# A change to a kernel

A Trainium2 kernel in raw Bass. Each change is traced through the code before it is run; then its result is given, and at the end why.

## The inputs

The reference program's inputs, by name, type and shape:

~~~text
x: float32 [6250, 512]
src: int32 [100000]
dst: int32 [100000]
L0_gnn_W_self1: float32 [512, 512]
L0_gnn_W_neigh1: float32 [512, 512]
L0_gnn_b1: float32 [512]
L0_gnn_W_self2: float32 [512, 512]
L0_gnn_W_neigh2: float32 [512, 512]
L0_gnn_b2: float32 [512]
L0_ffn_Wg: float32 [512, 8]
L0_ffn_W1: float32 [8, 512, 512]
L0_ffn_b1: float32 [8, 512]
L0_ffn_W2: float32 [8, 512, 512]
L0_ffn_b2: float32 [8, 512]
L0_ffn_gamma: float32 [8, 512]
L0_ffn_beta: float32 [8, 512]
~~~

## The kernel

This version passes the check below. Parts that the changes do not touch are left out, as marked.

~~~python
from contextlib import ExitStack
import numpy as np
import concourse.bass as bass
from concourse import mybir
F32 = mybir.dt.float32
F32R = mybir.dt.float32r
I32 = mybir.dt.int32
U32 = mybir.dt.uint32
ALU = mybir.AluOpType
ACT = mybir.ActivationFunctionType
AX = mybir.AxisListType
P = 128
N, D, E = 6250, 512, 100000
NE = 8
KC = D // P
NT = -(-N // P)
LAST = N - P
EPS = 1e-5
ST = 17
RING = 6
EB, EP = 7, 112
ET = EB * EP
ETP = ET + ST
FAR = 1.0e6
CHUNKS = {0: 6, 6: 6, 12: 5}
SELW = 3
LN_ROWS = 4
LN_CH = -(-N // (P * LN_ROWS))
WSPLIT_AT = (6, 10)
REGION = (NT + 1) * P
YT = 2 * NT + NE + 1
TQ = YT + 1
CB = 7
def start_of(g):
    return min(g * P, LAST)
def build(nc, x, src, dst, w_self1, w_neigh1, b1, w_self2, w_neigh2, b2, Wg, W1, eb1, W2, eb2, gamma, beta, out):
    xn_d = nc.dram_tensor("xn_scratch", (N, D), F32, kind="Internal").ap()
    h1_d = nc.dram_tensor("h1_scratch", (N, D), F32, kind="Internal").ap()
    x2_d = nc.dram_tensor("x2_scratch", (N, D), F32, kind="Internal").ap()
    disp_d = nc.dram_tensor("dispatch_scratch", (NE * REGION, D), F32, kind="Internal").ap()
    y_d = nc.dram_tensor("expert_out_scratch", (YT * P, D), F32, kind="Internal").ap()
    with ExitStack() as ctx:
        def sem(name):
            return ctx.enter_context(nc.semaphore(name))
        def sbc(c, name, shape, dt=F32):
            return c.enter_context(nc.sbuf_tensor(name, shape, dt))
        def sb(name, shape, dt=F32):
            return sbc(ctx, name, shape, dt)
# ... lines 49 to 52 left out
        srcT = sb("srcT", [P, ETP], I32)
# ... lines 54 to 57 left out
        zero2 = sb("zero2", [2, P], F32R)
        zero_row = sb("zero_row", [2, D], F32R)
        one2 = sb("one2", [2, P], F32R)
        ones_col = sb("ones_col", [P, 2], F32R)
# ... lines 62 to 80 left out
        wg_s = sb("wg_s", [P, KC, NE])
# ... lines 82 to 179 left out
        with ExitStack() as c4:
            c_y = sbc(c4, "c_y", [P, CB, 2, D])
            c_x = sbc(c4, "c_x", [P, CB, D])
            c_t = sbc(c4, "c_t", [P, CB, D])
            c_idx = sbc(c4, "c_idx", [P, CB, 2], I32)
        ps = ctx.enter_context(nc.psum_tensor("ps", [P, 8, 512], F32))
        agg_p, deg_p, aT_p, sT_p, dense_p, xT_p, lg_p, pre_p = (ps[:, i, :] for i in range(8))
        mxT_p, mh_p, mhT_p, my_p = (ps[:, i, :] for i in range(4))
        s_const = sem("s_const")
        s_constv = sem("s_constv")
        s_ln_in = [sem(f"s_ln_in{i}") for i in range(3)]
        s_ln_st = sem("s_ln_st")
        s_ln_mv = sem("s_ln_mv")
# ... lines 193 to 220 left out
        L = [{n: sem(f"s{l + 1}_{n}") for n in names if (n[:4] != "rdeg" if l else n not in
# ... lines 222 to 224 left out
        L_rows = [s_rows + [sem(f"s{l + 1}_rows_loop")] for l in range(2)]
# ... lines 226 to 228 left out
        M = {n: sem(f"m_{n}") for n in ("x xT xHi xLo h relu hT hHi hLo y bst mv std r b norm gam out "
# ... lines 230 to 236 left out
        CONST, CONSTV = 16, 11
        TAB_DONE = 21
        CNT_DONE = 28
        block = ctx.enter_context(nc.Block())
        def value(eng, cell, top):
            return eng.value_load(cell, min_val=0, max_val=top)
        def all_tiles(eng):
            return eng.value_load(tab_tiles[0:1, NE:NE + 1], min_val=2 * NT, max_val=YT - 1)
        def last_but_one(eng):
            return eng.value_load(tab_end[0:1, 0:1], min_val=2 * NT - 2, max_val=YT - 3)
        def weights_hi(act, n, par):
            act.wait_ge(s_raw, n * 32 + 32)
            for m in range(2):
                act.activation(wts[par][:, m, 0], w_raw[:, m], ACT.Copy).then_inc(s_whi, 1)
        def weights_lo(dve, n, par):
            for m in range(2):
                dve.wait_ge(s_whi, n * 2 + m + 1)
                dve.tensor_tensor(wts[par][:, m, 1], w_raw[:, m], wts[par][:, m, 0].bitcast(F32),
                                  ALU.subtract).then_inc(s_wlo, 1)
        def alone(eng, semaphore, v):
            eng.wait_ge(semaphore, v)
            eng.sem_inc(s_passed, 1)
        def within(v, top):
            return v if isinstance(v, int) else v.with_bounds(min_val=0, max_val=top)
        def layer(eng, step, hooks, opening=None, tail=None):
            back = max([d for fs in hooks.values() for _, d in fs] + [0])
            def tile(g):
                at = (lambda t, i: t[0:1, i:i + 1]) if isinstance(g, int) else (lambda t, i: t[0:1, bass.ds(i, 1)])
                x0 = value(eng, at(tab_extra, g), NT * ET)
                x1 = value(eng, at(tab_extra, g + 1), NT * ET)
                t0 = value(eng, at(tab_first, g), ET)
                if opening:
                    opening(g, x0 + g * ST)
                for k in range(ST + 1):
                    for f, d in hooks.get(k, []):
                        if not isinstance(g, int) or g >= d:
                            f(g - d)
                    if k < ST:
                        step(k, g, x0 + (g * ST + k), None, t0 + k)
                with eng.If_lt(eng.to_reg(x0), eng.to_reg(x1)):
                    with eng.Fori(x0, x1) as x:
                        step(ST, g, x + (g + 1) * ST, x, within(t0 + ST + (x - x0), ETP - 1))
                if tail:
                    tail(g)
            for g in range(back + 1):
                tile(g)
            with eng.Fori(back + 1, NT) as g:
                tile(g)
            for g in range(NT, NT + back):
                for k in sorted(hooks):
                    for f, d in hooks[k]:
                        if g - d < NT:
                            f(g - d)
        def ring(k):
            return k % RING if k < ST else RING - 1
        def free_at(k, i):
            if k >= ST:
                return i + RING
            if k >= RING:
                return i + 1
            return i + (RING - k + min(k - (ST % RING - 1), 0))
        def rows_at(t, n):
            return t[start_of(n):start_of(n) + P, :] if isinstance(n, int) else t[bass.ds(n * P, P), :]
        @block.sync
        def _(sp):
            def load_chunk(c):
                r0 = min(c * P * LN_ROWS, N - P * LN_ROWS)
                sp.dma_start(ln_in[c % 3][:], x[r0:r0 + P * LN_ROWS, :].rearrange("(p j) d -> p j d", p=P)) \
                    .then_inc(s_ln_in[c % 3], 16)
            def store_chunk(c):
                r0 = min(c * P * LN_ROWS, N - P * LN_ROWS)
                sp.wait_ge(s_ln_out, c + 1)
                if c == LN_CH - 1:
                    sp.wait_ge(s_xn, 16 * c)
                sp.dma_start(xn_d[r0:r0 + P * LN_ROWS, :].rearrange("(p j) d -> p j d", p=P),
                             ln_out[c % 3][:]).then_inc(s_xn, 16)
            def load_set(n, wa, wb, ba, bb):
                if not (isinstance(n, int) and n == 0):
                    sp.wait_ge(s_wset, n)
                sp.dma_start(w_raw[:, 0], wa.rearrange("(k p) n -> p k n", p=P)).then_inc(s_raw, 16)
                sp.dma_start(w_raw[:, 1], wb.rearrange("(k p) n -> p k n", p=P)).then_inc(s_raw, 16)
                for j, b in enumerate((ba, bb)):
                    sp.dma_start(bias_raw[:, j, :], b.to_broadcast([2, D])).then_inc(s_brow, 16)
# ... lines 320 to 342 left out
            for l, own, res_d, res in ((0, xn_d, h1_d, h_t), (1, h1_d, x2_d, x2_t)):
                S = L[l]
# ... lines 345 to 349 left out
                def load_tile(n):
                    if not (isinstance(n, int) and n == 0):
                        alone(sp, S["selfT"], n)
                        sp.wait_ge(S["self"], n * 16)
                    elif l == 1:
                        sp.wait_ge(L[0]["selfT"], NT)
                    sp.dma_start(self_t[:], rows_at(own, n)).then_inc(S["self"], 16)
                    if l == 1:
                        if not (isinstance(n, int) and n == 0):
                            sp.wait_ge(S["res"], n)
                            sp.wait_ge(S["xt"], n * 16)
                        sp.dma_start(x_t[:], rows_at(x, n)).then_inc(S["xt"], 16)
                def store_tile(n):
                    sp.wait_ge(S["res"], n + 1)
                    if isinstance(n, int):
                        sp.wait_ge(S["store"], 16 * n)
                    sp.dma_start(rows_at(res_d, n), res[:]).then_inc(S["store"], 16)
# ... lines 367 to 380 left out
            def load_x(q):
                row = value(sp, tab_row[0:1, q:q + 1] if isinstance(q, int) else tab_row[0:1, bass.ds(q, 1)],
                            NE * REGION - P)
                if not (isinstance(q, int) and q == 0):
                    sp.wait_ge(M["xT"], q)
                sp.dma_start(m_x[:], disp_d[bass.ds(row, P), :]).then_inc(M["x"], 16)
            def store_y(q):
                alone(sp, M["out"], q + 2)
                sp.dma_start(y_d[q * P:(q + 1) * P, :] if isinstance(q, int) else y_d[bass.ds(q * P, P), :],
                             m_y[:]).then_inc(M["store"], 16)
# ... lines 391 to 402 left out
            def combine_loads(a):
                for j in range(CB):
                    n = a * CB + j
                    if not (isinstance(a, int) and a == 0):
                        alone(sp, s_ct, n - CB + 1)
                        alone(sp, s_cx[j], 16 * a)
                    sp.dma_start(c_x[:, j, :], rows_at(x2_d, n)).then_inc(s_cx[j], 16)
            def combine_stores(a):
                for j in range(CB):
                    n = a * CB + j
                    sp.wait_ge(s_cacc, n + 1)
                    if isinstance(n, int) and n == NT - 1:
                        sp.wait_ge(s_out, 16 * n)
                    sp.dma_start(rows_at(out, n), c_t[:, j, :]).then_inc(s_out, 16)
# ... lines 417 to 425 left out
        def _(pool):
            k = [0]
            def did(ins, wait=False):
                k[0] += 1
                ins.then_inc(s_const, 1)
                if wait:
                    pool.wait_ge(s_const, k[0])
# ... lines 433 to 486 left out
            for l, rows_d in ((0, xn_d), (1, h1_d)):
                S = L[l]
# ... lines 489 to 493 left out
                    pool.iota(ti_i[:], pattern=[[0, NE], [P, NT]], base=0, channel_multiplier=0).then_inc(s_const2, 1)
                    pool.iota(tq_i[:], pattern=[[1, TQ]], base=0, channel_multiplier=0).then_inc(s_const2, 1)
                def gather(k, g, i, x, t):
                    if k in CHUNKS:
                        alone(pool, S["lo"], i + CHUNKS[k])
                        alone(pool, S["idx"], g * len(CHUNKS) + (list(CHUNKS).index(k) + 1))
                    if k == ST:
                        alone(pool, S["lo"], i + ST)
                        pool.tensor_copy(idx[:, k:k + 1], srcT[:, bass.ds(t, 1)]).then_inc(S["idxx"], 1)
                        alone(pool, S["idxx"], x + 1)
                    pool.indirect_dma_start(
                        rows[:, k, :], None, rows_d,
                        bass.IndirectOffsetOnAxis(ap=idx[:, k:k + 1], axis=0)).then_inc(L_rows[l][k], 16)
                def scatter(n):
                    alone(pool, S["posi"], n + 1)
                    for j in range(2):
                        pool.indirect_dma_start(
                            disp_d, bass.IndirectOffsetOnAxis(ap=pos_now[:, j:j + 1], axis=0),
                            xn2_t[:], None) \
                            .then_inc(S["scat"], 16)
                layer(pool, gather, {15: [(scatter, 2)]} if l == 1 else {})
            def load_expert(n, e, par):
                at = (lambda t: t[e:e + 1]) if isinstance(e, int) else (lambda t: t[bass.ds(e, 1)])
                for m, w in enumerate((W1, W2)):
                    pool.dma_start(w_raw[:, m], at(w).rearrange("a (k p) n -> p (a k) n", p=P)).then_inc(s_raw_p, 16)
                for m, b in enumerate((eb1, eb2)):
                    pool.dma_start(bias_raw[:, m, :], at(b).to_broadcast([2, D])).then_inc(s_brow_p, 16)
                affine(e, par)
            def affine(e, par):
                at = (lambda t: t[e:e + 1]) if isinstance(e, int) else (lambda t: t[bass.ds(e, 1)])
                for t, d in ((gam, gamma), (bet, beta)):
                    pool.dma_start(t[:, par], at(d).to_broadcast([P, D])).then_inc(M["aff"], 16)
            pool.wait_ge(L[1]["evac"], NT)
            pool.wait_ge(L[1]["scat"], 32 * NT)
            pool.wait_ge(s_cnt, CNT_DONE)
# ... lines 529 to 531 left out
            load_expert(3, 1, 1)
            pool.wait_ge(L[1]["dense"], NT)
            pool.wait_ge(M["aff"], 64)
            split_set(3, 1)
            qT = all_tiles(pool)
            with pool.Fori(qT, YT) as j:
                pool.dma_start(y_d[bass.ds(j * P, P), :], zrow[:]).then_inc(s_yzero, 16)
            rest = pool.value_load(tab_end[0:1, 1:2], min_val=1, max_val=YT - 2 * NT)
            alone(pool, s_yzero, rest * 16)
# ... lines 541 to 570 left out
        def _(act):
            act.wait_ge(s_const, CONST)
            def ln_sqrt(c):
                act.wait_ge(s_ln_mv, c + 1)
                act.activation(ln_std[c % 2][:], ln_mv[c % 2][:, :, 1], ACT.Sqrt, bias=eps_col[:, 0:1],
                               scale=1.0).then_inc(s_ln_std, 1)
            def ln_norm(c):
                act.wait_ge(s_ln_b, c + 1)
                if c >= 3:
                    act.wait_ge(s_xn, 16 * (c - 2))
                for j in range(LN_ROWS):
                    i = act.activation(ln_out[c % 3][:, j, :], ln_in[c % 3][:, j, :], ACT.Identity,
                                       bias=ln_b[c % 2][:, j:j + 1], scale=ln_r[c % 2][:, j:j + 1])
                i.then_inc(s_ln_out, 1)
# ... lines 585 to 592 left out
            for l in range(2):
                S = L[l]
# ... lines 595 to 597 left out
                act.activation(idx[:, 0:ST], srcT[:, bass.ds(value(act, tab_first[0:1, 0:1], ET), ST)],
                               ACT.Copy).then_inc(S["idx"], len(CHUNKS))
                first_next = [None]
                def next_tile(g, i0):
                    at = tab_first[0:1, g + 1:g + 2] if isinstance(g, int) else tab_first[0:1, bass.ds(g + 1, 1)]
                    first_next[0] = value(act, at, ET)
                def half(k, g, i, x, t):
                    act.wait_ge(L_rows[l][k], (g + (l * NT + 1)) * 16 if x is None else x * 16 + 16)
                    act.wait_ge(S["seg"], free_at(k, i))
                    act.activation(r_hi[:, ring(k), :], rows[:, k, :], ACT.Copy).then_inc(S["hi"], 1)
                    for a, w in CHUNKS.items():
                        if k == a + w - 1 and k < ST:
                            act.activation(idx[:, a:a + w], srcT[:, bass.ds(first_next[0] + a, w)],
                                           ACT.Copy).then_inc(S["idx"], 1)
                def evac(g):
                    act.wait_ge(S["node"], g + 1)
                    if l == 0:
                        act.wait_ge(S["rdeg"], g + 1)
                    act.wait_ge(S["aggT"], g)
                    act.activation(agg_s[:], agg_p, ACT.Identity,
                                   scale=rdeg[:, g:g + 1] if isinstance(g, int) else
                                   rdeg[:, bass.ds(g, 1)]).then_inc(S["evac"], 1)
                def self_hi(n):
                    act.wait_ge(S["selfT"], n + 1)
                    act.wait_ge(S["selfUsed"], n)
                    act.activation(sT[:, 0].rearrange("p k n -> p (k n)"), sT_p, ACT.Copy).then_inc(S["selfHi"], 1)
                def agg_hi(n):
                    act.wait_ge(S["aggT"], n + 1)
                    act.wait_ge(S["dense"], n)
                    act.activation(aT[:, 0].rearrange("p k n -> p (k n)"), aT_p, ACT.Copy).then_inc(S["aggHi"], 1)
                def relu(n):
                    act.wait_ge(S["dense"], n + 1)
                    act.wait_ge(S["store"], n * 16)
                    act.activation(h_t[:], dense_p, ACT.Relu).then_inc(S["res"], 1)
                def sqrt2(n):
                    act.wait_ge(S["mv"], n + 1)
                    act.activation(std[:], mv[:, 1:2], ACT.Sqrt, bias=eps_col[:, 0:1],
                                   scale=1.0).then_inc(S["std"], 1)
                def norm2(n):
                    act.wait_ge(S["nmr"], n + 1)
                    act.wait_ge(S["scat"], n * 32)
                    act.wait_ge(S["xT"], n)
                    act.activation(xn2_t[:], x2_t[:], ACT.Identity, bias=nmr[:, 0:1],
                                   scale=rstd[:, 0:1]).then_inc(S["xn2"], 1)
                def xT_copy(n):
                    act.wait_ge(S["xT"], n + 1)
                    act.wait_ge(S["logit"], n)
                    act.activation(xT[:].rearrange("p k n -> p (k n)"), xT_p, ACT.Copy).then_inc(S["xTc"], 1)
                hooks = {2: [(evac, 1)], 4: [(agg_hi, 1)], 11: [(self_hi, 0)]}
                if l == 0:
                    hooks[10] = [(relu, 1)]
                else:
                    hooks.update({12: [(sqrt2, 1)], 15: [(norm2, 1)], 17: [(xT_copy, 1)]})
                layer(act, half, hooks, opening=next_tile)
            def x_hi(q):
                act.wait_ge(M["xT"], q + 1)
                act.wait_ge(M["h"], q)
                act.activation(m_xT[:, 0].rearrange("p k n -> p (k n)"), mxT_p, ACT.Copy).then_inc(M["xHi"], 1)
            def h_hi(q):
                act.wait_ge(M["hT"], q + 1)
                act.wait_ge(M["y"], q + 1)
                act.activation(m_hT[:, 0].rearrange("p k n -> p (k n)"), mhT_p, ACT.Copy).then_inc(M["hHi"], 1)
            def m_relu(q):
                act.wait_ge(M["h"], q + 1)
                act.wait_ge(M["hT"], q)
                act.activation(m_h[:], mh_p, ACT.Relu).then_inc(M["relu"], 1)
            def m_norm(q):
                act.wait_ge(M["mv"], q + 1)
                act.activation(m_std[:], m_mv[:, 1:2], ACT.Sqrt, bias=eps_col[:, 0:1],
                               scale=1.0).then_inc(M["std"], 1)
                act.wait_ge(M["b"], q + 1)
                act.wait_ge(M["gam"], q)
                act.activation(m_n[:], my_p, ACT.Identity, bias=m_b[:, 0:1],
                               scale=m_r[:, 0:1]).then_inc(M["norm"], 1)
# ... lines 672 to 674 left out
            def tile_m(q):
                if not isinstance(q, int) or q >= 1:
                    h_hi(q - 1)
                if not isinstance(q, int) or q >= 2:
                    m_norm(q - 2)
                m_relu(q)
                x_hi(q + 1)
# ... lines 682 to 692 left out
        def _(dve):
            kv = [0]
            def didv(ins, wait=False):
                kv[0] += 1
                ins.then_inc(s_constv, 1)
                if wait:
                    dve.wait_ge(s_constv, kv[0])
# ... lines 700 to 713 left out
            def t(ins, wait=True):
                kt[0] += 1
                ins.then_inc(s_tab, 1)
                if wait:
                    dve.wait_ge(s_tab, kt[0])
            def ln_stats(c):
                dve.wait_ge(s_ln_in[c % 3], 16 * (c // 3 + 1))
                for j in range(LN_ROWS):
                    i = dve.bn_stats(ln_bst[c % 2][:, j, :], ln_in[c % 3][:, j, :])
                i.then_inc(s_ln_st, 1)
                dve.wait_ge(s_ln_st, c + 1)
                if c >= 2:
                    dve.wait_ge(s_ln_out, c - 1)
                for j in range(LN_ROWS):
                    i = dve.bn_aggr(ln_mv[c % 2][:, j, :], ln_bst[c % 2][:, j, :])
                i.then_inc(s_ln_mv, 1)
            def ln_scale(c):
                dve.wait_ge(s_ln_std, c + 1)
                if c >= 2:
                    dve.wait_ge(s_ln_out, c - 1)
                dve.reciprocal(ln_r[c % 2][:], ln_std[c % 2][:]).then_inc(s_ln_r, 1)
                dve.wait_ge(s_ln_r, c + 1)
                dve.scalar_tensor_tensor(out=ln_b[c % 2][:], in0=ln_mv[c % 2][:, :, 0], scalar=-1.0,
                                         in1=ln_r[c % 2][:], op0=ALU.mult, op1=ALU.mult).then_inc(s_ln_b, 1)
# ... lines 738 to 780 left out
            for l in range(2):
                S = L[l]
# ... lines 783 to 797 left out
                dve.sem_inc(S["lo"], ST)
                def tile_iota(g, i0):
                    dve.wait_ge(S["lo"], i0 + ST)
                    dve.tensor_scalar(iota_g[:], iota[:], start_col[:, bass.ds(g, 1)], None,
                                      ALU.add).then_inc(S["iota"], 1)
                    dve.wait_ge(S["iota"], g + 1)
                def other_half(k, g, i, x, t):
                    if k % SELW == 0 or k == ST:
                        w = min(SELW, ST - k) if k < ST else 1
                        a = ring(k)
                        dve.wait_ge(S["seg"], free_at(k + w - 1, i + (w - 1)))
                        dve.tensor_tensor(
                            sel[:, a:a + w, :], iota_g[:].unsqueeze(1).to_broadcast([P, w, P]),
                            dstT[:, bass.ds(t, w)].unsqueeze(2).to_broadcast([P, w, P]), ALU.is_equal)
                    dve.wait_ge(L_rows[l][k], (g + (l * NT + 1)) * 16 if x is None else x * 16 + 16)
                    dve.wait_ge(S["hi"], i + 1)
                    dve.tensor_tensor(r_lo[:, ring(k), :], rows[:, k, :], r_hi[:, ring(k), :].bitcast(F32),
                                      ALU.subtract).then_inc(S["lo"], 1)
                def degree(g):
                    dve.wait_ge(S["node"], g + 1)
                    dve.tensor_scalar(deg_m[:], deg_p[:, 0:1], 1.0, None, ALU.max).then_inc(S["rdeg0"], 1)
                    dve.wait_ge(S["rdeg0"], g + 1)
                    dve.reciprocal(rdeg[:, g:g + 1] if isinstance(g, int) else rdeg[:, bass.ds(g, 1)],
                                   deg_m[:]).then_inc(S["rdeg"], 1)
                def self_lo(n):
                    dve.wait_ge(S["selfHi"], n + 1)
                    dve.tensor_tensor(sT[:, 1].rearrange("p k n -> p (k n)"), sT_p,
                                      sT[:, 0].rearrange("p k n -> p (k n)").bitcast(F32),
                                      ALU.subtract).then_inc(S["selfLo"], 1)
                def agg_lo(n):
                    dve.wait_ge(S["aggHi"], n + 1)
                    dve.tensor_tensor(aT[:, 1].rearrange("p k n -> p (k n)"), aT_p,
                                      aT[:, 0].rearrange("p k n -> p (k n)").bitcast(F32),
                                      ALU.subtract).then_inc(S["aggLo"], 1)
                def residual(n):
                    dve.wait_ge(S["dense"], n + 1)
                    dve.wait_ge(S["xt"], n * 16 + 16)
                    dve.wait_ge(S["store"], n * 16)
                    dve.wait_ge(S["xn2"], n)
                    dve.scalar_tensor_tensor(out=x2_t[:], in0=dense_p, scalar=0.0, in1=x_t[:], op0=ALU.max,
                                             op1=ALU.add).then_inc(S["res"], 1)
                    dve.wait_ge(S["res"], n + 1)
                    dve.bn_stats(bst[:], x2_t[:]).then_inc(S["bst"], 1)
                    alone(dve, S["bst"], n + 1)
                    dve.bn_aggr(mv[:], bst[:]).then_inc(S["mv"], 1)
                def scales(n):
                    dve.wait_ge(S["std"], n + 1)
                    dve.reciprocal(rstd[:], std[:]).then_inc(S["rstd"], 1)
                    dve.wait_ge(S["rstd"], n + 1)
                    dve.scalar_tensor_tensor(out=nmr[:], in0=mv[:, 0:1], scalar=-1.0, in1=rstd[:],
                                             op0=ALU.mult, op1=ALU.mult).then_inc(S["nmr"], 1)
                def top_two(n):
                    one = (lambda a: a[:, :, n:n + 1]) if isinstance(n, int) else (lambda a: a[:, :, bass.ds(n, 1)])
                    dve.wait_ge(S["logit"], n + 1)
                    dve.tensor_copy(lg[:], lg_p[:, 0:NE]).then_inc(S["lg"], 1)
                    alone(dve, S["lg"], n + 1)
                    dve.max(mx8[:], lg[:]).then_inc(S["mx"], 1)
                    alone(dve, S["mx"], n + 1)
                    dve.max_index(ix8[:], mx8[:], lg[:]).then_inc(S["ix"], 1)
                    dve.tensor_copy(one(top2[:]), mx8[:, 0:2].unsqueeze(2))
                    dve.wait_ge(S["ix"], n + 1)
                    dve.tensor_copy(e01[:], ix8[:, 0:2]).then_inc(S["e01"], 1)
                    dve.wait_ge(S["e01"], n + 1)
                    for j in range(2):
                        dve.tensor_scalar(mask[:, j, :], iota[:, 0:NE], e01[:, j:j + 1], None,
                                          ALU.is_equal).then_inc(S[f"m{j}"], 1)
                    dve.wait_ge(S["m1"], n + 1)
                    dve.tensor_tensor(mask_s[:], mask[:, 0, :], mask[:, 1, :], ALU.add).then_inc(S["msum"], 1)
                def places(n):
                    dve.wait_ge(S["pref"], n + 1)
                    dve.tensor_tensor(place[:], run[:], pre_p[:, 0:NE], ALU.add).then_inc(S["place"], 1)
                    dve.wait_ge(S["place"], n + 1)
                    dve.tensor_tensor(run[:], run[:], pre_p[:, NE:2 * NE], ALU.add).then_inc(S["run"], 1)
                    dve.tensor_tensor(prod[:], mask[:], place[:].unsqueeze(1).to_broadcast([P, 2, NE]),
                                      ALU.mult).then_inc(S["prod"], 1)
                    dve.wait_ge(S["prod"], n + 1)
                    pf = posf[:, n, :] if isinstance(n, int) else posf[:, bass.ds(n, 1), :].rearrange("p a j -> p (a j)")
                    dve.tensor_reduce(out=pf, in_=prod[:], axis=AX.X, op=ALU.add).then_inc(S["pos"], 1)
                    dve.wait_ge(S["pos"], n + 1)
                    alone(dve, S["scat"], n * 32)
                    dve.tensor_copy(pos_now[:], pf).then_inc(S["posi"], 1)
                hooks = {4: [(agg_lo, 1)], 12: [(self_lo, 0)]}
                if l == 0:
                    hooks[1] = [(degree, 1)]
                else:
                    hooks.update({10: [(residual, 1)], 12: [(self_lo, 0), (scales, 1)], 2: [(top_two, 2)],
                                  6: [(places, 2)]})
                layer(dve, other_half, hooks, opening=tile_iota)
            kc = [0]
            def cstep(ins):
                kc[0] += 1
                ins.then_inc(s_cnt, 1)
                dve.wait_ge(s_cnt, kc[0])
# ... lines 891 to 931 left out
            def x_lo(q):
                dve.wait_ge(M["xHi"], q + 1)
                dve.tensor_tensor(m_xT[:, 1].rearrange("p k n -> p (k n)"), mxT_p,
                                  m_xT[:, 0].rearrange("p k n -> p (k n)").bitcast(F32),
                                  ALU.subtract).then_inc(M["xLo"], 1)
            def h_lo(q):
                dve.wait_ge(M["hHi"], q + 1)
                dve.tensor_tensor(m_hT[:, 1].rearrange("p k n -> p (k n)"), mhT_p,
                                  m_hT[:, 0].rearrange("p k n -> p (k n)").bitcast(F32),
                                  ALU.subtract).then_inc(M["hLo"], 1)
            def m_stats(q):
                dve.wait_ge(M["y"], q + 2)
                dve.bn_stats(m_bst[:], my_p).then_inc(M["bst"], 1)
                alone(dve, M["bst"], q + 1)
                dve.bn_aggr(m_mv[:], m_bst[:]).then_inc(M["mv"], 1)
            def m_scales(q):
                dve.wait_ge(M["std"], q + 1)
                dve.reciprocal(m_r[:], m_std[:]).then_inc(M["r"], 1)
                dve.wait_ge(M["r"], q + 1)
                dve.scalar_tensor_tensor(out=m_b[:], in0=m_mv[:, 0:1], scalar=-1.0, in1=m_r[:],
                                         op0=ALU.mult, op1=ALU.mult).then_inc(M["b"], 1)
            def m_affine(q, par, sets):
                alone(dve, s_wset, sets)
                at = lambda t: t[:, bass.ds(par, 1), :].rearrange("p a d -> p (a d)")
                dve.wait_ge(M["norm"], q + 1)
                dve.tensor_tensor(m_ng[:], m_n[:], at(gam), ALU.mult).then_inc(M["gam"], 1)
                dve.wait_ge(M["gam"], q + 1)
                dve.wait_ge(M["store"], q * 16)
                dve.tensor_tensor(m_y[:], m_ng[:], at(bet), ALU.add).then_inc(M["out"], 1)
            def of_tile(eng, table, q, top):
                return value(eng, table[0:1, q:q + 1] if isinstance(q, int) else table[0:1, bass.ds(q, 1)], top)
# ... lines 963 to 965 left out
            def tile_m(q):
                if not isinstance(q, int) or q >= 2:
                    par = of_tile(dve, tab_par, q - 2, 1)
                    sets = of_tile(dve, tab_set, q - 2, NE + 3)
                    m_stats(q - 2)
                if not isinstance(q, int) or q >= 1:
                    h_lo(q - 1)
                if not isinstance(q, int) or q >= 2:
                    m_scales(q - 2)
                    m_affine(q - 2, par, sets)
                x_lo(q + 1)
# ... lines 977 to 1014 left out
        def _(pe):
            pe.wait_ge(s_const, CONST)
            pe.wait_ge(s_tab, 11)
            pe.transpose(ps[0:NT, 4, 0:EP], first_c[:], ident[0:EP, 0:EP])
            pe.transpose(ps[0:NT, 4, P:P + EP], end_c[:], ident[0:EP, 0:EP]).then_inc(s_tabT, 1)
            for j in range(2):
                for b in range(EB):
# ... lines 1022 to 1028 left out
            def product(out_ap, w, lhs, chunks, stop):
                for k in chunks:
                    for a, b in ((0, 0), (1, 0), (0, 1)):
                        i = pe.matmul(out_ap, lhs[:, a, k, :], w[:, b, k, :], start=False,
                                      stop=stop and k == chunks[-1] and (a, b) == (0, 1))
                return i
            pe.wait_ge(s_tab, TAB_DONE)
            for l in range(2):
                S = L[l]
                pe.sem_inc(S["seg"], RING)
                def opening(g, i0):
                    pe.wait_ge(S["evac"], g)
                    pe.matmul(agg_p, zero2[:], zero_row[:], start=True, stop=False)
                    if l == 0:
                        pe.matmul(deg_p[:, 0:2], zero2[:], zero_row[:, 0:2], start=True, stop=False)
                def sums(k, g, i, x, t):
                    a = ring(k)
                    pe.wait_ge(S["lo"], i + (1 + ST))
                    if l == 0:
                        pe.matmul(deg_p[:, 0:2], sel[:, a, :], ones_col[:], start=False, stop=False)
                    pe.matmul(agg_p, sel[:, a, :], r_hi[:, a, :], start=False, stop=False)
                    pe.matmul(agg_p, sel[:, a, :], r_lo[:, a, :], start=False, stop=False).then_inc(S["seg"], 1)
                def closing(g):
                    if l == 0:
                        pe.matmul(deg_p[:, 0:2], zero2[:], zero_row[:, 0:2], start=False, stop=True)
                    pe.matmul(agg_p, zero2[:], zero_row[:], start=False, stop=True).then_inc(S["node"], 1)
                def self_t_t(n):
                    pe.wait_ge(S["self"], n * 16 + 16)
                    pe.wait_ge(S["selfLo"], n)
                    for k in range(KC):
                        i = pe.transpose(sT_p[:, k * P:(k + 1) * P], self_t[:, k * P:(k + 1) * P], ident[:])
                    i.then_inc(S["selfT"], 1)
                def agg_t(n):
                    pe.wait_ge(S["evac"], n + 1)
                    pe.wait_ge(S["aggLo"], n)
                    for k in range(KC):
                        i = pe.transpose(aT_p[:, k * P:(k + 1) * P], agg_s[:, k * P:(k + 1) * P], ident[:])
                    i.then_inc(S["aggT"], 1)
                def dense(k):
                    def step(n):
                        if k == 0:
                            pe.wait_ge(S["res"], n)
                            pe.wait_ge(s_wset, l + 1)
                            pe.matmul(dense_p, one2[:], bias[l][:, 0, :], start=True, stop=False)
                            pe.wait_ge(S["selfLo"], n + 1)
                        if k == KC:
                            pe.wait_ge(S["aggLo"], n + 1)
                        i = product(dense_p, wts[l][:, 1 - k // KC], sT if k < KC else aT, (k % KC,), k == 2 * KC - 1)
                        if k == KC - 1:
                            i.then_inc(S["selfUsed"], 1)
                        if k == 2 * KC - 1:
                            i.then_inc(S["dense"], 1)
                    return step
                def xT_t(n):
                    pe.wait_ge(S["xn2"], n + 1)
                    pe.wait_ge(S["xTc"], n)
                    for k in range(KC):
                        i = pe.transpose(xT_p[:, k * P:(k + 1) * P], xn2_t[:, k * P:(k + 1) * P], ident[:])
                    i.then_inc(S["xT"], 1)
                def logits(n):
                    pe.wait_ge(S["xTc"], n + 1)
                    pe.wait_ge(s_wg, 16)
                    pe.wait_ge(S["lg"], n)
                    for k in range(KC):
                        i = pe.matmul(lg_p[:, 0:NE], xT[:, k, :], wg_s[:, k, :], start=k == 0, stop=k == KC - 1)
                    i.then_inc(S["logit"], 1)
                def prefix(n):
                    pe.wait_ge(S["msum"], n + 1)
                    pe.wait_ge(S["run"], n)
                    pe.matmul(pre_p[:, 0:NE], upper[:], mask_s[:], start=True, stop=True)
                    pe.matmul(pre_p[:, NE:2 * NE], onesq[:], mask_s[:], start=True, stop=True).then_inc(S["pref"], 1)
                hooks = {k + 1: [(dense(k), 1)] for k in range(2 * KC)}
                hooks[0] = [(agg_t, 1)]
                hooks[9] = [(self_t_t, 0)]
                if l == 1:
                    hooks[3].append((prefix, 2))
                    hooks.update({14: [(xT_t, 1)], 17: [(logits, 1)]})
                layer(pe, sums, hooks, opening=opening, tail=closing)
            def x_t_m(q):
                pe.wait_ge(M["x"], q * 16 + 16)
                pe.wait_ge(M["xLo"], q)
                for k in range(KC):
                    i = pe.transpose(mxT_p[:, k * P:(k + 1) * P], m_x[:, k * P:(k + 1) * P], ident[:])
                i.then_inc(M["xT"], 1)
            def mm1(q, w):
                pe.wait_ge(M["relu"], q)
                pe.matmul(mh_p, one2[:], w[1][:, 0, :], start=True, stop=False)
                pe.wait_ge(M["xLo"], q + 1)
                product(mh_p, w[0][:, 0], m_xT, range(KC), True).then_inc(M["h"], 1)
            def h_t_m(q):
                pe.wait_ge(M["relu"], q + 1)
                pe.wait_ge(M["hLo"], q)
                for k in range(KC):
                    i = pe.transpose(mhT_p[:, k * P:(k + 1) * P], m_h[:, k * P:(k + 1) * P], ident[:])
                i.then_inc(M["hT"], 1)
            def mm2(q, w):
                pe.wait_ge(M["norm"], q)
                pe.matmul(my_p, one2[:], w[1][:, 1, :], start=True, stop=False)
                pe.wait_ge(M["hLo"], q + 1)
                product(my_p, w[0][:, 1], m_hT, range(KC), True).then_inc(M["y"], 1)
            def of_tile(table, q, top):
                return value(pe, table[0:1, q:q + 1] if isinstance(q, int) else table[0:1, bass.ds(q, 1)], top)
            def weights_of(q):
                par = of_tile(tab_par, q, 1)
                return wts_all[:, bass.ds(par * 2, 2)], bias_all[:, bass.ds(par * 2, 2)]
# ... lines 1134 to 1137 left out
            def tile_m(q):
                sets, w = of_tile(tab_set, q, NE + 3), weights_of(q)
                if not isinstance(q, int) or q >= 1:
                    w_before = weights_of(q - 1)
                    h_t_m(q - 1)
                pe.wait_ge(s_wset, sets)
                mm1(q, w)
                x_t_m(q + 1)
                if not isinstance(q, int) or q >= 1:
                    mm2(q - 1, w_before)
# ... lines 1148 to 1155 left out
_INS = ['x', 'src', 'dst', 'L0_gnn_W_self1', 'L0_gnn_W_neigh1', 'L0_gnn_b1', 'L0_gnn_W_self2', 'L0_gnn_W_neigh2',
        'L0_gnn_b2', 'L0_ffn_Wg', 'L0_ffn_W1', 'L0_ffn_b1', 'L0_ffn_W2', 'L0_ffn_b2', 'L0_ffn_gamma', 'L0_ffn_beta']
def kernel(**inputs):
# ... lines 1159 to 1162 left out
    for name in _INS:
        a = np.ascontiguousarray(inputs[name])
        arrays[f"in_{name}"] = a
        args.append(nc.dram_tensor(f"in_{name}", a.shape, mybir.dt.from_np(a.dtype), kind="ExternalInput").ap())
    args.append(nc.dram_tensor("out_0", (N, D), F32, kind="ExternalOutput").ap())
# ... lines 1168 to 1171 left out
~~~

## The check

Each version is built for the chip and then run in the instruction-level simulator with its race detector on. The run must end, and the outputs must be finite and agree with the reference within bounds. A version can fail by a data race, a semaphore race, a deadlock, NaN or inf, wrong values, a read of memory that it has not written, or a refusal by the build. The simulator fills memory that was never written with NaN and refuses most reads of bytes that still belong to an earlier tile.

## Change 1, to the kernel above

~~~diff
--- before.py
+++ after.py
@@ -183,7 +183,14 @@
             c_t = sbc(c4, "c_t", [P, CB, D])
             c_idx = sbc(c4, "c_idx", [P, CB, 2], I32)
         ps = ctx.enter_context(nc.psum_tensor("ps", [P, 8, 512], F32))
-        agg_p, deg_p, aT_p, sT_p, dense_p, xT_p, lg_p, pre_p = (ps[:, i, :] for i in range(8))
+        aT_p, sT_p, dense_p, xT_p = (ps[:, i, :] for i in range(2, 6))
+        lg_p, pre_p = ps[:, 6, 0:NE], ps[:, 7, 0:2 * NE]
+        def agg_of(g):
+            return ps[:, g % 2, :] if isinstance(g, int) else \
+                ps[:, bass.ds(g % 2, 1), :].rearrange("p a d -> p (a d)")
+        def deg_of(g):
+            return ps[:, 6 + g % 2, 0:2] if isinstance(g, int) else \
+                ps[:, bass.ds(g % 2 + 6, 1), 0:2].rearrange("p a d -> p (a d)")
         mxT_p, mh_p, mhT_p, my_p = (ps[:, i, :] for i in range(4))
         s_const = sem("s_const")
         s_constv = sem("s_constv")
@@ -274,8 +281,10 @@
                     if k < ST:
                         step(k, g, x0 + (g * ST + k), None, t0 + k)
                 with eng.If_lt(eng.to_reg(x0), eng.to_reg(x1)):
-                    with eng.Fori(x0, x1) as x:
-                        step(ST, g, x + (g + 1) * ST, x, within(t0 + ST + (x - x0), ETP - 1))
+                    step(ST, g, x0 + (g + 1) * ST, x0, within(t0 + ST, ETP - 1))
+                with eng.If_lt(eng.to_reg(x0 + 1), eng.to_reg(x1)):
+                    with eng.Fori(x0 + 1, x1) as x:
+                        step(ST + 1, g, x + (g + 1) * ST, x, within(t0 + ST + (x - x0), ETP - 1))
                 if tail:
                     tail(g)
             for g in range(back + 1):
@@ -290,7 +299,7 @@
         def ring(k):
             return k % RING if k < ST else RING - 1
         def free_at(k, i):
-            if k >= ST:
+            if k > ST:
                 return i + RING
             if k >= RING:
                 return i + 1
@@ -497,13 +506,14 @@
                     if k in CHUNKS:
                         alone(pool, S["lo"], i + CHUNKS[k])
                         alone(pool, S["idx"], g * len(CHUNKS) + (list(CHUNKS).index(k) + 1))
-                    if k == ST:
-                        alone(pool, S["lo"], i + ST)
-                        pool.tensor_copy(idx[:, k:k + 1], srcT[:, bass.ds(t, 1)]).then_inc(S["idxx"], 1)
+                    slot = min(k, ST)
+                    if k >= ST:
+                        alone(pool, S["lo"], i if k == ST else i + ST)
+                        pool.tensor_copy(idx[:, ST:ST + 1], srcT[:, bass.ds(t, 1)]).then_inc(S["idxx"], 1)
                         alone(pool, S["idxx"], x + 1)
                     pool.indirect_dma_start(
-                        rows[:, k, :], None, rows_d,
-                        bass.IndirectOffsetOnAxis(ap=idx[:, k:k + 1], axis=0)).then_inc(L_rows[l][k], 16)
+                        rows[:, slot, :], None, rows_d,
+                        bass.IndirectOffsetOnAxis(ap=idx[:, slot:slot + 1], axis=0)).then_inc(L_rows[l][slot], 16)
                 def scatter(n):
                     alone(pool, S["posi"], n + 1)
                     for j in range(2):
@@ -511,7 +521,7 @@
                             disp_d, bass.IndirectOffsetOnAxis(ap=pos_now[:, j:j + 1], axis=0),
                             xn2_t[:], None) \
                             .then_inc(S["scat"], 16)
-                layer(pool, gather, {15: [(scatter, 2)]} if l == 1 else {})
+                layer(pool, gather, {2: [(scatter, 3)]} if l == 1 else {})
             def load_expert(n, e, par):
                 at = (lambda t: t[e:e + 1]) if isinstance(e, int) else (lambda t: t[bass.ds(e, 1)])
                 for m, w in enumerate((W1, W2)):
@@ -602,9 +612,9 @@
                     at = tab_first[0:1, g + 1:g + 2] if isinstance(g, int) else tab_first[0:1, bass.ds(g + 1, 1)]
                     first_next[0] = value(act, at, ET)
                 def half(k, g, i, x, t):
-                    act.wait_ge(L_rows[l][k], (g + (l * NT + 1)) * 16 if x is None else x * 16 + 16)
+                    act.wait_ge(L_rows[l][min(k, ST)], (g + (l * NT + 1)) * 16 if x is None else x * 16 + 16)
                     act.wait_ge(S["seg"], free_at(k, i))
-                    act.activation(r_hi[:, ring(k), :], rows[:, k, :], ACT.Copy).then_inc(S["hi"], 1)
+                    act.activation(r_hi[:, ring(k), :], rows[:, min(k, ST), :], ACT.Copy).then_inc(S["hi"], 1)
                     for a, w in CHUNKS.items():
                         if k == a + w - 1 and k < ST:
                             act.activation(idx[:, a:a + w], srcT[:, bass.ds(first_next[0] + a, w)],
@@ -614,7 +624,7 @@
                     if l == 0:
                         act.wait_ge(S["rdeg"], g + 1)
                     act.wait_ge(S["aggT"], g)
-                    act.activation(agg_s[:], agg_p, ACT.Identity,
+                    act.activation(agg_s[:], agg_of(g), ACT.Identity,
                                    scale=rdeg[:, g:g + 1] if isinstance(g, int) else
                                    rdeg[:, bass.ds(g, 1)]).then_inc(S["evac"], 1)
                 def self_hi(n):
@@ -643,11 +653,11 @@
                     act.wait_ge(S["xT"], n + 1)
                     act.wait_ge(S["logit"], n)
                     act.activation(xT[:].rearrange("p k n -> p (k n)"), xT_p, ACT.Copy).then_inc(S["xTc"], 1)
-                hooks = {2: [(evac, 1)], 4: [(agg_hi, 1)], 11: [(self_hi, 0)]}
+                hooks = {3: [(evac, 1)], 6: [(agg_hi, 1)], 15: [(self_hi, 0)]}
                 if l == 0:
-                    hooks[10] = [(relu, 1)]
+                    hooks[17] = [(relu, 1)]
                 else:
-                    hooks.update({12: [(sqrt2, 1)], 15: [(norm2, 1)], 17: [(xT_copy, 1)]})
+                    hooks.update({2: [(sqrt2, 2)], 4: [(norm2, 2)], 8: [(xT_copy, 2)]})
                 layer(act, half, hooks, opening=next_tile)
             def x_hi(q):
                 act.wait_ge(M["xT"], q + 1)
@@ -802,20 +812,20 @@
                                       ALU.add).then_inc(S["iota"], 1)
                     dve.wait_ge(S["iota"], g + 1)
                 def other_half(k, g, i, x, t):
-                    if k % SELW == 0 or k == ST:
-                        w = min(SELW, ST - k) if k < ST else 1
+                    if k % SELW == 0 or k >= ST:
+                        w = max(min(SELW, ST - k), 1)
                         a = ring(k)
                         dve.wait_ge(S["seg"], free_at(k + w - 1, i + (w - 1)))
                         dve.tensor_tensor(
                             sel[:, a:a + w, :], iota_g[:].unsqueeze(1).to_broadcast([P, w, P]),
                             dstT[:, bass.ds(t, w)].unsqueeze(2).to_broadcast([P, w, P]), ALU.is_equal)
-                    dve.wait_ge(L_rows[l][k], (g + (l * NT + 1)) * 16 if x is None else x * 16 + 16)
+                    dve.wait_ge(L_rows[l][min(k, ST)], (g + (l * NT + 1)) * 16 if x is None else x * 16 + 16)
                     dve.wait_ge(S["hi"], i + 1)
-                    dve.tensor_tensor(r_lo[:, ring(k), :], rows[:, k, :], r_hi[:, ring(k), :].bitcast(F32),
+                    dve.tensor_tensor(r_lo[:, ring(k), :], rows[:, min(k, ST), :], r_hi[:, ring(k), :].bitcast(F32),
                                       ALU.subtract).then_inc(S["lo"], 1)
                 def degree(g):
                     dve.wait_ge(S["node"], g + 1)
-                    dve.tensor_scalar(deg_m[:], deg_p[:, 0:1], 1.0, None, ALU.max).then_inc(S["rdeg0"], 1)
+                    dve.tensor_scalar(deg_m[:], deg_of(g)[:, 0:1], 1.0, None, ALU.max).then_inc(S["rdeg0"], 1)
                     dve.wait_ge(S["rdeg0"], g + 1)
                     dve.reciprocal(rdeg[:, g:g + 1] if isinstance(g, int) else rdeg[:, bass.ds(g, 1)],
                                    deg_m[:]).then_inc(S["rdeg"], 1)
@@ -849,7 +859,7 @@
                 def top_two(n):
                     one = (lambda a: a[:, :, n:n + 1]) if isinstance(n, int) else (lambda a: a[:, :, bass.ds(n, 1)])
                     dve.wait_ge(S["logit"], n + 1)
-                    dve.tensor_copy(lg[:], lg_p[:, 0:NE]).then_inc(S["lg"], 1)
+                    dve.tensor_copy(lg[:], lg_p).then_inc(S["lg"], 1)
                     alone(dve, S["lg"], n + 1)
                     dve.max(mx8[:], lg[:]).then_inc(S["mx"], 1)
                     alone(dve, S["mx"], n + 1)
@@ -876,12 +886,11 @@
                     dve.wait_ge(S["pos"], n + 1)
                     alone(dve, S["scat"], n * 32)
                     dve.tensor_copy(pos_now[:], pf).then_inc(S["posi"], 1)
-                hooks = {4: [(agg_lo, 1)], 12: [(self_lo, 0)]}
+                hooks = {6: [(agg_lo, 1)], 15: [(self_lo, 0)]}
                 if l == 0:
-                    hooks[1] = [(degree, 1)]
+                    hooks[2] = [(degree, 1)]
                 else:
-                    hooks.update({10: [(residual, 1)], 12: [(self_lo, 0), (scales, 1)], 2: [(top_two, 2)],
-                                  6: [(places, 2)]})
+                    hooks.update({16: [(residual, 1)], 2: [(scales, 2)], 11: [(top_two, 2)], 14: [(places, 2)]})
                 layer(dve, other_half, hooks, opening=tile_iota)
             kc = [0]
             def cstep(ins):
@@ -1037,21 +1046,22 @@
                 S = L[l]
                 pe.sem_inc(S["seg"], RING)
                 def opening(g, i0):
-                    pe.wait_ge(S["evac"], g)
-                    pe.matmul(agg_p, zero2[:], zero_row[:], start=True, stop=False)
+                    if not (isinstance(g, int) and g < 2):
+                        pe.wait_ge(S["evac"], g - 1)
+                    pe.matmul(agg_of(g), zero2[:], zero_row[:], start=True, stop=False)
                     if l == 0:
-                        pe.matmul(deg_p[:, 0:2], zero2[:], zero_row[:, 0:2], start=True, stop=False)
+                        pe.matmul(deg_of(g), zero2[:], zero_row[:, 0:2], start=True, stop=False)
                 def sums(k, g, i, x, t):
                     a = ring(k)
                     pe.wait_ge(S["lo"], i + (1 + ST))
                     if l == 0:
-                        pe.matmul(deg_p[:, 0:2], sel[:, a, :], ones_col[:], start=False, stop=False)
-                    pe.matmul(agg_p, sel[:, a, :], r_hi[:, a, :], start=False, stop=False)
-                    pe.matmul(agg_p, sel[:, a, :], r_lo[:, a, :], start=False, stop=False).then_inc(S["seg"], 1)
+                        pe.matmul(deg_of(g), sel[:, a, :], ones_col[:], start=False, stop=False)
+                    pe.matmul(agg_of(g), sel[:, a, :], r_hi[:, a, :], start=False, stop=False)
+                    pe.matmul(agg_of(g), sel[:, a, :], r_lo[:, a, :], start=False, stop=False).then_inc(S["seg"], 1)
                 def closing(g):
                     if l == 0:
-                        pe.matmul(deg_p[:, 0:2], zero2[:], zero_row[:, 0:2], start=False, stop=True)
-                    pe.matmul(agg_p, zero2[:], zero_row[:], start=False, stop=True).then_inc(S["node"], 1)
+                        pe.matmul(deg_of(g), zero2[:], zero_row[:, 0:2], start=False, stop=True)
+                    pe.matmul(agg_of(g), zero2[:], zero_row[:], start=False, stop=True).then_inc(S["node"], 1)
                 def self_t_t(n):
                     pe.wait_ge(S["self"], n * 16 + 16)
                     pe.wait_ge(S["selfLo"], n)
@@ -1090,19 +1100,18 @@
                     pe.wait_ge(s_wg, 16)
                     pe.wait_ge(S["lg"], n)
                     for k in range(KC):
-                        i = pe.matmul(lg_p[:, 0:NE], xT[:, k, :], wg_s[:, k, :], start=k == 0, stop=k == KC - 1)
+                        i = pe.matmul(lg_p, xT[:, k, :], wg_s[:, k, :], start=k == 0, stop=k == KC - 1)
                     i.then_inc(S["logit"], 1)
                 def prefix(n):
                     pe.wait_ge(S["msum"], n + 1)
                     pe.wait_ge(S["run"], n)
                     pe.matmul(pre_p[:, 0:NE], upper[:], mask_s[:], start=True, stop=True)
                     pe.matmul(pre_p[:, NE:2 * NE], onesq[:], mask_s[:], start=True, stop=True).then_inc(S["pref"], 1)
-                hooks = {k + 1: [(dense(k), 1)] for k in range(2 * KC)}
-                hooks[0] = [(agg_t, 1)]
-                hooks[9] = [(self_t_t, 0)]
+                hooks = {2 * k: [(dense(k), 1)] for k in range(2 * KC)}
+                hooks[3] = [(agg_t, 1)]
+                hooks[13] = [(self_t_t, 0)]
                 if l == 1:
-                    hooks[3].append((prefix, 2))
-                    hooks.update({14: [(xT_t, 1)], 17: [(logits, 1)]})
+                    hooks.update({5: [(xT_t, 2)], 9: [(logits, 2)], 11: [(prefix, 2)]})
                 layer(pe, sums, hooks, opening=opening, tail=closing)
             def x_t_m(q):
                 pe.wait_ge(M["x"], q * 16 + 16)
~~~

### Trace

1. The hunks in order.
 - PSUM: `agg_of(g)` is bank g%2, `deg_of(g)` is bank 6+g%2. `lg_p` and `pre_p` shrink to columns of banks 6 and 7; banks 2 to 5 stay.
 - `layer`: the first extra runs as step ST inside an `If`; later extras run as step ST+1 in a `Fori`.
 - `free_at`: step ST falls to the `k >= RING` branch.
 - `gather`: slot `min(k, ST)`, and a new `lo` wait for the first extra. `scatter` moves to hook 2, distance 3.
 - ACT: `min(k, ST)`, `agg_of`, new hooks.
 - DVE: the same clamps, `deg_of`, new hooks.
 - PE: `opening` waits `evac` for g-1, skipped for g<2; `agg_of`/`deg_of`; new hooks.

2. Bank reuse. NT=49. Does `opening(g)` overwrite a bank still being read? At g=2 it writes bank 0 after `evac >= 1`, so evac(0) has read bank 0. At g=25 it needs evac >= 24, so tile 23 (bank 1) is read. At g=48 it needs 47, so tile 46 is read. For g=0 and 1 the banks have had no tile of this layer. In layer 0 `evac(g)` also waits `rdeg >= g+1`, so the degree read of bank 6+g%2 precedes reuse too. While PE sums into bank g%2, ACT reads the other bank: no collision, which the Trainium skill's PSUM page defines per bank and quadrant.

3. Layer boundary. Layer 1 opens bank 0 with no wait, and tile 48 of layer 0 lies in bank 0. The PE epilogue of layer 0 runs `agg_t(48)`, which waits `evac >= 49`, before layer 1 starts on the same engine. That evac followed degree(48), the last reader of bank 6, before `logits` writes it. The MoE banks 0 to 3 are covered alike: `agg_t(48)` in layer 1 closes 0 and 1, and `aggLo` and `selfLo` close 2 and 3. Table code on banks before layer 0 is partly left out; PE passes `TAB_DONE` first.

4. Accumulation. `start=True` on `agg_of(g)` clears its whole bank, and no other open group is in it. `deg_of` is written only for l == 0, `lg_p` and `pre_p` only for l == 1, so banks 6 and 7 never hold both kinds. The `agg_of` and `deg_of` operands stay N=512 or N=2 inside one bank.

5. Ring slots for extras. Does the weaker `free_at` for step 17 still protect slot 5? Let the first extra have index i. Slot 5 was last used by k=11, index i-6. `seg` starts at 6, so `seg >= i+1` means i-5 completed sums, which includes index i-6. The second extra uses k=18: `i+RING` means i sums, including index i-1. The next tile's k=5 wants tile-start sums, which includes the last extra. Slots 0 to 4 at k<=4 need start-5+k sums past, and `i+2` means i-4 completed, exactly enough. Closed.

6. Sel widths. k=17: `max(min(3, 0), 1)` is 1; k=18: `max(-1, 1)` is 1. k=15 gives 2, slots 3 and 4. `a = ring(k)` is 5 for both extras.

7. Rows slot 17 and `idx` column 17. The first extra now waits `lo >= i`. `lo` starts at 17, so i-17 halves are finished, the count up to the tile's start. The slot's previous use lies in an earlier tile, so it is consumed by DVE, and `lo` follows `hi`, so by ACT too. That gather had landed before they read, so `idx` column 17 is free. The second extra waits `i+17`, i halves. The k=12 wait is already i12+5=i17, so the new wait cannot add a block. `idxx` reaches x+1 with x=x0, then x0+1 and on: continuous. `L_rows[l][17]` gives x*16+16, one transfer in flight at a time.

8. Empty and single extras. x1=x0: both `If_lt` are false. x1=x0+1: only the first. x1=x0+3: the loop runs x0+1 and x0+2, with index x+(g+1)*17 and column t0+17+(x-x0). Pool, ACT, DVE and PE share `layer`, so counts match.

9. Deadlock in layer 0, tile g. PE hook 0 wants `res >= g-1` (ACT tile g-1 hook 17, after PE hook 14 there) and `selfLo >= g` (DVE tile g-1 hook 15). PE hook 3 wants evac(g-1): ACT hook 3, behind halves 0 to 2, which need start-2 sums; rdeg comes from DVE hook 2 behind sel 0, which needs start-2 sums. ACT hook 6 needs PE hook 3. PE hook 8 needs DVE hook 6, whose sel at k=3 needs start sums, all done. ACT hook 15 needs PE hook 13; PE step 12 needs DVE's k=12 group, which needs nine sums of this tile. ACT hook 17 needs PE hook 14. No cycle.

10. Layer 1, tile g. sqrt2(g-2) needs residual(g-2), DVE tile g-1 hook 16. scales at DVE hook 2 needs ACT hook 2. norm2 at ACT hook 4 needs nmr and `scat >= 32(g-2)`: scatter(g-3), Pool tile g hook 2, which needs places(g-3) from DVE tile g-1 hook 14. xT_t at PE 5 needs ACT 4; xT_copy at ACT 8 needs PE 5; logits at PE 9 needs ACT 8, whose half 7 needs sums through step 1. top_two at DVE 11 needs PE 9; prefix at PE 11 needs DVE 11, whose sel at 9 needs sums through step 5. places at DVE 14 needs PE 11 and scatter(g-3). residual(g-1) at DVE 16 needs PE 14. All edges run forward.

11. Single buffers under the longer distance. `x2_t`: residual(g-1) waits `xn2 >= g-1`, so norm2(g-2) has read it; that same chain frees `mv`, `std`, `rstd` and `nmr`. `xn2_t`: norm2(n) waits `scat >= 32n` and `xT >= n`. `pos_now`: places(n) waits `scat >= 32n`. `mask` is written at 11 and read at 14 of one tile. `pre_p`: prefix(n) waits `run >= n`.

12. SP. `load_tile(n)` issues the self load after `selfT >= n`, then blocks on `res >= n`, which is tile n hook 16. Of SP's work, PE hook 13 of tile n needs only the self load. The order of self before residual holds, 13 against 16, or 17 for relu. The SP loop itself is not printed, so its exact interleaving is unseen.

13. Epilogue. Pool back=3: passes 49, 50 and 51 give scatter 46, 47 and 48. norm2(48) in ACT pass 50 needs scatter(47), Pool pass 50, after places(47) in DVE pass 49. The final `scat` of 32*49 is reached. Hook dictionaries: no key is overwritten (DVE keeps 6 and 15, PE adds odd keys only).

14. Build. `bass.ds(g % 2, 1)` on a register selects a PSUM bank for a PE output; dynamic slices already serve as PE operands, and the Trainium skill does not say anything against a register-held matmul output. Whether the builder takes `%` on a loop value is the only residue.

15. Weighing. No fault was followed to a failure. The riskiest access is `opening(g)` writing bank g%2 ahead of evac(g-1); `pe.wait_ge(S["evac"], g - 1)` closes it, with `agg_t(48)` closing the layer boundary. The forecast is a pass, with small doubt about dynamic-bank legality and unseen lines.

Verdict before the run: it passes the check (chance of passing: 82 in 100).

### Result

The version passed the check.

## Why change 1 passed

A near version failed with a data race:

~~~text
PsumBankConflict: PSUM bank conflict (core 0): PE WRITE(ps) and the earlier DVE READ(ps) both use PSUM bank 7, partitions 0-31, and nothing orders them: the earlier instruction is DVE instruction #196 and engine PE is only synchronized with DVE instructions through #191.
Prior Instruction I-4862 : DVE TensorScalarPtr wait:S[s1_node]>=1 out=[dt.float32@deg_m_set:[[1, 128], [1, 1]]] in=[dt.float32@ps_set+3584:[[4096, 128], [1, 1]], 1] op0=AluOpType.max reverse0=False op1=AluOpType.bypass reverse1=False apply_transpose=False is_tensor_scalar_addr=False is_scalar_tensor_tensor=False is_tensor_tensor_scan=False negate_second_output=False  update:S[s1_rdeg0]++1
[cut]
~~~

From that version to this one:

~~~diff
--- before.py
+++ after.py
@@ -185,10 +185,11 @@
         ps = ctx.enter_context(nc.psum_tensor("ps", [P, 8, 512], F32))
         aT_p, sT_p, dense_p, xT_p = (ps[:, i, :] for i in range(2, 6))
-        lg_p, pre_p = ps[:, 7, 0:NE], ps[:, 7, 64:64 + 2 * NE]
+        lg_p, pre_p = ps[:, 6, 0:NE], ps[:, 7, 0:2 * NE]
         def agg_of(g):
             return ps[:, g % 2, :] if isinstance(g, int) else \
                 ps[:, bass.ds(g % 2, 1), :].rearrange("p a d -> p (a d)")
         def deg_of(g):
-            return ps[:, 7, (g % 2) * 2:(g % 2) * 2 + 2] if isinstance(g, int) else ps[:, 7, bass.ds((g % 2) * 2, 2)]
+            return ps[:, 6 + g % 2, 0:2] if isinstance(g, int) else \
+                ps[:, bass.ds(g % 2 + 6, 1), 0:2].rearrange("p a d -> p (a d)")
         mxT_p, mh_p, mhT_p, my_p = (ps[:, i, :] for i in range(4))
         s_const = sem("s_const")
~~~

The riskiest place is PE starting tile g+1 while tile g is still being read. `opening(1)` carries no wait, because `evac` is skipped for g < 2, so it can run while DVE is in `degree(0)`.

In the near version every `deg_of` lies in bank 7, at different columns. The message's read waits on `s1_node>=1` and starts at element 3584 = 7*512, which is `degree(0)` in layer 0. The PE write is cut from the message; it is likely a `deg_of(1)` matmul. Disjoint columns do not help: the Trainium skill's PSUM page keeps engines apart by bank and quadrant, and the message reports bank 7, partitions 0-31.

In this version `ps[:, 6 + g % 2, 0:2]` gives tile 0 bank 6 and tile 1 bank 7. Bank 6 returns at tile 2, after `pe.wait_ge(S["evac"], g - 1)` has reached 1. `evac(0)` itself waited for `rdeg` >= 1, so `degree(0)` had read the bank. The same wait protects `agg_of`.

Sharing banks 6 and 7 with `lg_p` and `pre_p` is safe because `deg_of` is used only when l == 0. At the layer change `agg_t(48)` waits for `evac` >= 49, which follows degree(48).

On a chip. No chip run of this version is shown, and a pass in the simulator leaves that open.

The trace in hindsight. The forecast was right. Step 2 decided it: reuse two tiles later, after `evac`, which in layer 0 also covers the degree read. Step 3 closes the layer change.

Step 5 has one slip: "need start-5+k sums past". start-5+k is the index of the last user of that slot when there are no extras, so start-4+k completed sums are needed; `i+2` gives i-4 = start-4+k, and its "exactly enough" holds.

The other recounts agree, among them the nine sums in step 9, the six sums behind step 10's sel at 9, and scatters 46 to 48 in step 13.

Step 12 leaned on an SP loop that is not printed, and said so; step 3 touched left-out table code. The pass settles step 14's doubt about `g % 2` in the build.

To carry over. When PE is allowed to run a tile ahead of the reader, check that every accumulator that PE writes for the next tile while the reader may still use the last one, small ones such as a degree column included, alternates by PSUM bank or quadrant and not only by column, and that the wait before a bank returns covers all of its readers.
